# A change to a kernel

A Trainium2 kernel in raw Bass. Each change is traced through the code before it is run; then its result is given, and at the end why.

## The inputs

From the reference program:

~~~python
kernel_name = 'mk_prb_d4_jaxref_r8_773fc1'
~~~

The reference program's inputs, by name, type and shape:

~~~text
L0_attn_x: float32 [8, 256, 128]
L0_attn_Wq: float32 [128, 128]
L0_attn_Wk: float32 [128, 128]
L0_attn_Wv: float32 [128, 128]
L0_attn_Wo: float32 [128, 128]
L0_attn_bo: float32 [128]
L0_attn_Wf: float32 [8, 64]
L0_attn_bf: float32 [64]
L0_ffn_router_gate: float32 [128, 8]
L0_ffn_gate_w: float32 [8, 128, 512]
L0_ffn_up_w: float32 [8, 128, 512]
L0_ffn_down_w: float32 [8, 512, 128]
L1_attn_w_kv_down: float32 [128, 128]
L1_attn_w_kv_up: float32 [128, 2048]
L1_attn_w_q: float32 [128, 1024]
L1_attn_w_out: float32 [1024, 128]
L1_ffn_wg: float32 [128, 8]
L1_ffn_W1: float32 [8, 128, 512]
L1_ffn_b1: float32 [8, 512]
L1_ffn_W2: float32 [8, 512, 128]
L1_ffn_b2: float32 [8, 128]
L2_attn_Wq: float32 [128, 128]
L2_attn_bq: float32 [128]
L2_attn_Wk: float32 [128, 128]
L2_attn_bk: float32 [128]
L2_ffn_router_w: float32 [8, 128]
L2_ffn_w1: float32 [8, 128, 512]
L2_ffn_b1: float32 [8, 512]
L2_ffn_w2: float32 [8, 512, 128]
L2_ffn_b2: float32 [8, 128]
L3_attn_gain: float32 []
L3_attn_w_q: float32 [128, 128]
L3_attn_w_k: float32 [128, 128]
L3_attn_w_v: float32 [128, 128]
L3_attn_w_o: float32 [128, 128]
L3_ffn_W_r: float32 [128, 128]
L3_ffn_W_k: float32 [128, 128]
L3_ffn_W_v: float32 [128, 128]
L3_ffn_mu_r: float32 [128]
L3_ffn_mu_k: float32 [128]
~~~

## The kernel

This version passes the check below. Parts that the changes do not touch are left out, as marked.

~~~python
from contextlib import ExitStack, contextmanager
import numpy as np
import concourse.bass as bass
from concourse import mybir
ALU = mybir.AluOpType
ACT = mybir.ActivationFunctionType
AX = mybir.AxisListType
F32 = mybir.dt.float32
BF16 = mybir.dt.bfloat16
I32 = mybir.dt.int32
P = 128
BATCHES = 8
SEQ = 256
D = 128
TOKENS = BATCHES * SEQ
TILES = TOKENS // P
HEADS = 16
# ... lines 18 to 26 left out
HS = 64
LAG = 2
# ... lines 29 to 38 left out
    B.used_semaphores = list(handles.values())
# ... lines 40 to 47 left out
def setup(nc, I, B):
    with phase(nc, B, "setup", "x_in w_in zeroed rows_zero made ints wf_ready feat_psum feat_sbuf wt_psum wt_sbuf const") as (block, s):
        @block.sync
        def _(sp):
# ... lines 52 to 54 left out
            for half in range(2):
                sp.dma_start(B.bf_col[half * FEAT:(half + 1) * FEAT, :], columns(I["L0_attn_bf"])).then_inc(s["w_in"], 16)
# ... lines 57 to 63 left out
            for h in range(HEADS):
# ... lines 65 to 68 left out
        def _(pool):
            nc.gpsimd.memset(B.zeros[:, :], 0.0).then_inc(s["zeroed"], 1)
            nc.gpsimd.memset(B.wf_diag[:, :], 0.0).then_inc(s["zeroed"], 1)
            nc.gpsimd.memset(B.ident[:, :], 0.0).then_inc(s["made"], 1)
            nc.gpsimd.memset(B.ones[:, :], 1.0).then_inc(s["made"], 1)
            nc.gpsimd.memset(B.ident_b[:, :], 0.0).then_inc(s["made"], 1)
            nc.gpsimd.memset(B.causal_b[:, :], 0.0).then_inc(s["made"], 1)
            pool.wait_ge(s["made"], 4)
            for m in (B.ident, B.ident_b):
                nc.gpsimd.affine_select(out=m[:, :], in_=m[:, :], compare_op=ALU.not_equal, fill=1.0, base=0,
                                        pattern=[[-1, P]], channel_multiplier=1).then_inc(s["made"], 1)
            nc.gpsimd.affine_select(out=B.causal_b[:, :], in_=B.causal_b[:, :], compare_op=ALU.is_ge, fill=NEG, base=0,
                                    pattern=[[-1, P]], channel_multiplier=1).then_inc(s["made"], 1)
            v = B.same_head[:, :].rearrange("p (h j) -> p h j", j=8)
            ones = B.ones[:, :].rearrange("p (h j) -> p h j", j=8)
            nc.gpsimd.affine_select(out=v, in_=ones, compare_op=ALU.is_ge, fill=0.0, base=0,
                                    pattern=[[-8, HEADS], [0, 8]], channel_multiplier=1).then_inc(s["made"], 1)
            pool.wait_ge(s["made"], 8)
            nc.gpsimd.affine_select(out=v, in_=v, compare_op=ALU.is_ge, fill=0.0, base=7,
                                    pattern=[[8, HEADS], [0, 8]], channel_multiplier=-1).then_inc(s["made"], 1)
            pool.wait_ge(s["made"], 9)
            nc.gpsimd.tensor_copy(B.head_mask[:, :], v[:, :, 0]).then_inc(s["made"], 1)
            nc.gpsimd.iota(B.expert_m8[:, :, :], pattern=[[0, TILES], [1, EXPERTS]], base=-EXPERTS, channel_multiplier=0,
                           allow_small_or_imprecise_dtypes=True).then_inc(s["ints"], 1)
            nc.gpsimd.iota(B.int_a[:, :], pattern=[[1, P]], base=P, channel_multiplier=-1).then_inc(s["ints"], 1)
            nc.gpsimd.iota(B.int_b[:, :], pattern=[[0, 1]], base=0, channel_multiplier=1).then_inc(s["ints"], 1)
# ... lines 95 to 101 stand in the diff
            nc.gpsimd.affine_select(out=B.low_expert[:, :], in_=B.same_expert[:, :], compare_op=ALU.is_gt, fill=0.0,
                                    base=0, pattern=[[1, P]], channel_multiplier=-1).then_inc(s["ints"], 1)
        @block.vector
        def _(dve):
            dve.wait_ge(s["ints"], 3 + GATE_BITS)
            nc.vector.tensor_scalar(B.int_a[:, :], B.int_a[:, :], 7, None, ALU.bitwise_and).then_inc(s["const"], 1)
            nc.vector.tensor_scalar(B.int_b[:, :], B.int_b[:, :], 7, None, ALU.bitwise_and).then_inc(s["const"], 1)
            dve.wait_ge(s["const"], 2)
            nc.vector.tensor_scalar(B.same_expert[:, :], B.int_a[:, :], 0.0, None, ALU.is_equal).then_inc(s["const"], 1)
            nc.vector.tensor_copy(B.own_expert[:, :], B.int_b[:, :]).then_inc(s["const"], 1)
            nc.vector.tensor_copy(B.gate_bits_f[:, :], B.gate_bits[:, :]).then_inc(s["const"], 1)
            dve.wait_ge(s["made"], 9)
            nc.vector.tensor_scalar(B.not_same_head[:, :], B.same_head[:, :], -1.0, -NEG, ALU.add, ALU.mult).then_inc(s["const"], 1)
            for n in range(4):
                dve.wait_ge(s["feat_psum"], n + 1)
                w, half = (B.wqf, B.wkf)[n // 2], n % 2
                nc.vector.tensor_copy(w[:, half * 512:half * 512 + 512], B.ps[:, n % 2, :]).then_inc(s["feat_sbuf"], 1)
        @block.scalar
        def _(act):
            act.wait_ge(s["zeroed"], 1)
            for rows, cap, parts in ((B.rows0, CAP0, 4), (B.rows1, CAP1, 2), (B.rows2, CAP2, 2)):
                n = EXPERTS * cap * D // P // parts
                flat = rows.rearrange("r d -> (r d)").rearrange("(p a) -> p a", p=P)
# ... lines 125 to 127 left out
            nc.scalar.activation(B.wqt[:, :, :], B.ps[:, 2, 0:256].rearrange("p (a b) -> p a b", a=2),
                                 ACT.Copy).then_inc(s["wt_sbuf"], 1)
            act.wait_ge(s["rows_zero"], 16 * 8)
        @block.tensor
        def _(pe):
            pe.wait_ge(s["w_in"], 16 * 11)
            pe.wait_ge(s["made"], 5)
            for n, w in enumerate((B.wq0, B.wk0)):
                nc.tensor.transpose(B.ps[:, 2, n * P:(n + 1) * P], w[:, :], B.ident[:, :]).then_inc(s["wt_psum"], 1)
            pe.wait_ge(s["wt_sbuf"], 1)
            pe.wait_ge(s["wf_ready"], 16 * HEADS)
# ... lines 139 to 143 left out
def norm_and_route(nc, B, layer, cap):
    ps_t, ps_log, ps_te, ps_col = B.ps[:, 0:2, :], B.ps[:, 2, 0:P], B.ps[:, 3, 0:P], B.ps[:, 4, :]
    ps_te2 = B.ps[:, 5, 0:P]
    with phase(nc, B, f"route{layer}", "link centred squared var rstd xn xt_psum xt logits shifted exp onehot te_psum counted "
# ... lines 148 to 150 left out
        def _(act):
            def transposed(g):
                act.wait_ge(s["xt_psum"], g + 1)
                nc.scalar.activation(B.xn_t[:, g * 512:(g + 1) * 512], ps_t[:, g % 2, :], ACT.Copy).then_inc(s["xt"], 1)
# ... lines 155 to 163 left out
            if layer < 3:
                act.wait_ge(s["shifted"], 1)
                nc.scalar.activation(B.r_exp[:, :, :], B.r_a[:, :, :], ACT.Exp).then_inc(s["exp"], 1)
# ... lines 167 to 173 left out
        def _(pe):
# ... lines 175 to 193 left out
            nc.tensor.transpose(ps_te, B.r_choice[:, :, :].rearrange("p t e -> p (t e)"), B.ident[:, :]).then_inc(s["te_psum"], 1)
# ... lines 195 to 207 left out
            nc.tensor.transpose(ps_te2, B.te_slot[:, :], B.ident[:, :]).then_inc(s["slots_tok"], 1)
        @block.vector
        def _(dve):
# ... lines 211 to 217 left out
            def centre(g):
# ... lines 219 to 221 left out
                nc.vector.tensor_tensor(B.xn[:, t, :], B.x_res[:, t, :], per_tile(B.mean[:, t], D), ALU.add).then_inc(s["centred"], 1)
            def spread(g):
# ... lines 224 to 227 left out
                nc.vector.tensor_scalar(B.variance[:, t], B.variance[:, t], 1.0 / D, LN_EPS, ALU.mult, ALU.add).then_inc(s["var"], 1)
            def scale(g):
                t = group(g)
                dve.wait_ge(s["rstd"], g + 1)
                nc.vector.tensor_tensor(B.xn[:, t, :], B.xn[:, t, :], per_tile(B.rstd[:, t], D), ALU.mult).then_inc(s["xn"], 1)
# ... lines 233 to 257 left out
            if layer == 0:
# ... lines 259 to 273 left out
                with dve.Fori(0, GATE_BITS) as n:
                    bit = bass.ds(n, 1)
                    nc.vector.tensor_tensor(B.thr_try[:, :], B.thr[:, :], B.gate_bits[:, bit], ALU.bitwise_or).then_inc(s["link"], 1)
                    dve.wait_ge(s["link"], base + 3 * n + 1)
                    nc.vector.tensor_scalar(junk[:, :], te[:, :], B.thr_try[:, :].bitcast(F32), None, ALU.is_ge, ALU.add,
                                            accum_out=B.c_count[:, :]).then_inc(s["loop_cnt"], 1)
# ... lines 280 to 283 left out
                    nc.vector.tensor_tensor(B.thr[:, :], B.thr[:, :], B.thr_add[:, :], ALU.bitwise_or).then_inc(s["link"], 1)
# ... lines 285 to 287 left out
                nc.vector.tensor_scalar(keep[:, :], te[:, :], thr, None, ALU.is_gt, ALU.add,
                                        accum_out=B.c_above[:, :]).then_inc(s["counted"], 1)
# ... lines 290 to 292 left out
                nc.vector.tensor_reduce(B.c_ties[:, :], B.te_tie[:, :], AX.X, ALU.add).then_inc(s["counted"], 1)
# ... lines 294 to 306 left out
            nc.vector.tensor_reduce(B.c_kept[:, :], keep[:, :], AX.X, ALU.add).then_inc(s["counted"], 1)
# ... lines 308 to 332 left out
def linear_attention(nc, I, B):
    names = ("link scattered x_staged q_psum q_sbuf k_psum k_bias k_relu v_psum v_sbuf kv_psum kv_sbuf num_psum num_sbuf "
             "t_psum t_sbuf o_psum added w_next")
    ps = B.ps
    with phase(nc, B, "linear", names) as (block, s):
# ... lines 338 to 341 left out
        def _(act):
            with act.Fori(0, BATCHES) as b:
                act.wait_ge(s["v_psum"], b)
                act.nop()
                nc.scalar.activation(B.x_b[:, 0:SEQ], B.xn_t[:, bass.ds(b * SEQ, SEQ)], ACT.Copy).then_inc(s["x_staged"], 1)
                for j in range(4):
                    act.wait_ge(s["q_psum"], 4 * b + j + 1)
                    nc.scalar.activation(B.qf[:, 2 * j:2 * j + 2, :].rearrange("p a b -> p (a b)"), ps[:, j % 2, :], ACT.Relu,
                                         bias=B.bf_col[:, :]).then_inc(s["q_sbuf"], 1)
# ... lines 351 to 355 left out
                nc.scalar.activation(B.o_t[:, :, :].rearrange("p a b -> p (a b)"), ps[:, 7, 0:256], ACT.Copy).then_inc(s["t_sbuf"], 1)
        @block.tensor
        def _(pe):
            with pe.Fori(0, BATCHES) as b:
                pe.wait_ge(s["x_staged"], b + 1)
# ... lines 361 to 375 left out
                last.then_inc(s["v_psum"], 1)
# ... lines 377 to 392 left out
                for t in range(2):
                    last = nc.tensor.transpose(ps[:, 7, t * P:(t + 1) * P], B.o_nat[:, t, :], B.ident[:, :])
# ... lines 395 to 399 left out
                last.then_inc(s["o_psum"], 1)
        @block.vector
        def _(dve):
            with dve.Fori(0, BATCHES) as b:
                for j in range(4):
                    dve.wait_ge(s["k_psum"], 4 * b + j + 1)
                    nc.vector.tensor_tensor(B.kf[:, j // 2, (j % 2) * 512:(j % 2) * 512 + 512].rearrange("p (h f) -> p h f", f=FEAT),
                                            ps[:, 2 + j % 2, :].rearrange("p (h f) -> p h f", f=FEAT),
                                            B.bf_row[:, :].unsqueeze(1).to_broadcast([P, 8, FEAT]), ALU.add).then_inc(s["k_bias"], 1)
                dve.wait_ge(s["v_psum"], b + 1)
# ... lines 410 to 416 left out
                nc.vector.tensor_scalar(B.den[:, :], num[:, :, 8], 1e-6, None, ALU.max).then_inc(s["link"], 1)
                dve.wait_ge(s["link"], 2 * b + 1)
                nc.vector.reciprocal(B.den[:, :], B.den[:, :]).then_inc(s["link"], 1)
                dve.wait_ge(s["link"], 2 * b + 2)
                nc.vector.tensor_tensor(B.o_nat[:, :, :].rearrange("p t (h d) -> p (t h) d", d=8), num[:, :, 0:8],
                                        per_tile(B.den[:, :], 8), ALU.mult).then_inc(s["num_sbuf"], 1)
                dve.wait_ge(s["o_psum"], b + 1)
                xb = B.x_res[:, bass.ds(2 * b, 2), :]
                nc.vector.tensor_tensor(xb, xb, ps[:, 7, 256:512].rearrange("p (t d) -> p t d", d=D), ALU.add).then_inc(s["added"], 1)
        @block.sync
        def _(sp):
            for dst, src in ((B.w_kv_down[:, :], I["L1_attn_w_kv_down"]), (B.w_q[:, :], I["L1_attn_w_q"]),
                             (B.w_kv_up[:, :], I["L1_attn_w_kv_up"]), (B.w_out[:, :, :], I["L1_attn_w_out"].rearrange("(c p) d -> p c d", p=P))):
                sp.dma_start(dst, src).then_inc(s["w_next"], 16)
            sp.wait_ge(s["w_next"], 16 * 4)
def latent_attention(nc, I, B):
# ... lines 433 to 439 stand in the diff
            return (g % 2) * 2 + hh
        @block.sync
        def _(sp):
            loads = [(B.wq2[:, :], I["L2_attn_Wq"]), (B.wk2[:, :], I["L2_attn_Wk"]), (B.bq2[:, :], columns(I["L2_attn_bq"])),
                     (B.bk2[:, :], columns(I["L2_attn_bk"])), (B.bk2_row[:, :], row_on_all(I["L2_attn_bk"])),
                     (B.gain[:, :], row_on_all(I["L3_attn_gain"]))]
            loads += [(B.w3[:, n, :], w) for n, w in enumerate((I["L3_attn_w_q"], I["L3_attn_w_k"], I["L3_attn_w_v"], I["L3_attn_w_o"],
                                                                I["L3_ffn_W_r"], I["L3_ffn_W_k"], I["L3_ffn_W_v"]))]
            loads += [(B.mu[:, 0:1], columns(I["L3_ffn_mu_r"])), (B.mu[:, 1:2], columns(I["L3_ffn_mu_k"]))]
            for dst, src in loads:
                sp.dma_start(dst, src).then_inc(s["w_next"], 16)
            sp.wait_ge(s["w_next"], 16 * len(loads))
        @block.gpsimd
        def _(pool):
            scatter_rows(nc, pool, B, B.rows1, 1, EXPERTS * CAP1, s["scattered"])
        @block.tensor
        def _(pe):
            def projection(b, piece, parts):
                if piece >= 4:
                    pe.wait_ge(s["proj_a"], PIECES_A * b + piece - 3)
                bank = piece % 4
                for lo, hi, w, x in parts:
                    last = nc.tensor.matmul(ps[:, bank, lo:hi], w, x, start=True, stop=True)
                last.then_inc(s["proj_psum"], 1)
            def scores(b, g):
                n = G * b + g
# ... lines 466 to 483 stand in the diff
                                                   B.ident[:, :])
                last.then_inc(s["p_psum"], 1)
            def values(b, g):
# ... lines 487 to 506 stand in the diff
                    projection(b, 1 + c, [(i * SEQ, (i + 1) * SEQ, B.w_q[:, (2 * c + i) * P:(2 * c + i + 1) * P], x)
                                          for i in range(2)])
                pe.wait_ge(s["proj_a"], PIECES_A * b + 1)
# ... lines 510 to 603 stand in the diff
def small_head_attention(nc, B):
    ps = B.ps
    G = HEADS // 2
    SCALE = float(D) ** -0.5
    names = "link scattered x_staged proj_psum qk_sbuf v_sbuf wide s_psum maxed exped p_psum p_sbuf y_psum y_norm added scaled"
    with phase(nc, B, "small", names) as (block, s):
        def score_bank(g, hh):
            return (g % 2) * 2 + hh
        @block.gpsimd
        def _(pool):
            scatter_rows(nc, pool, B, B.rows2, 1, EXPERTS * CAP2, s["scattered"])
        @block.tensor
        def _(pe):
            def scores(b, g):
                n = G * b + g
                if g >= 2:
                    pe.wait_ge(s["exped"], n - 1)
                pe.wait_ge(s["wide"], n + 1)
                for hh in range(2):
                    for q in range(2):
                        last = nc.tensor.matmul(ps[:, score_bank(g, hh), q * SEQ:(q + 1) * SEQ],
                                                B.q_wide[:, 2 * g + hh, q * P:(q + 1) * P], B.k2_t[:, :], start=True, stop=True)
                last.then_inc(s["s_psum"], 1)
            def transposes(b, g):
                n = G * b + g
                pe.wait_ge(s["exped"], n + 1)
                pe.wait_ge(s["p_sbuf"], n)
                for hh in range(2):
                    for j in range(4):
                        last = nc.tensor.transpose(ps[:, 4 + hh, j * P:(j + 1) * P], B.p_nat[:, g % 2, hh, j * P:(j + 1) * P],
                                                   B.ident[:, :])
                last.then_inc(s["p_psum"], 1)
            def values(b, g):
                n = G * b + g
                pe.wait_ge(s["p_sbuf"], n + 1)
                if g >= 2:
                    pe.wait_ge(s["y_norm"], n - 1)
                for q in range(2):
                    for hh in range(2):
                        lo = 18 * q + 9 * hh
                        for k in range(2):
                            last = nc.tensor.matmul(ps[:, 6 + g % 2, lo:lo + 9], B.p_t[:, g % 2, hh, (2 * q + k) * P:(2 * q + k + 1) * P],
                                                    B.va0[:, k, 2 * g + hh, :], start=k == 0, stop=k == 1)
                last.then_inc(s["y_psum"], 1)
            with pe.Fori(0, BATCHES) as b:
                pe.wait_ge(s["x_staged"], b + 1)
                pe.wait_ge(s["y_norm"], G * b)
                for n, w in enumerate((B.wq2, B.wk2)):
                    nc.tensor.matmul(ps[:, 7, n * SEQ:(n + 1) * SEQ], w[:, :], B.x_b[:, 0:SEQ], start=True, stop=True)\
                        .then_inc(s["proj_psum"], 1)
                pe.wait_ge(s["exped"], G * b)
# ... lines 655 to 657 left out
                last.then_inc(s["proj_psum"], 1)
# ... lines 659 to 668 left out
        def _(act):
            act.wait_ge(s["scaled"], 1)
            with act.Fori(0, BATCHES) as b:
                act.wait_ge(s["proj_psum"], 3 * b)
                act.nop()
                nc.scalar.activation(B.x_b[:, 0:SEQ], B.xn_t[:, bass.ds(b * SEQ, SEQ)], ACT.Copy).then_inc(s["x_staged"], 1)
                act.wait_ge(s["proj_psum"], 3 * b + 2)
                nc.scalar.activation(B.q2_t[:, :], ps[:, 7, 0:SEQ], ACT.Identity, bias=B.bq2_scaled[:, :], scale=SCALE).then_inc(s["qk_sbuf"], 1)
                nc.scalar.activation(B.k2_t[:, :], ps[:, 7, SEQ:2 * SEQ], ACT.Identity, bias=B.bk2[:, :]).then_inc(s["qk_sbuf"], 1)
# ... lines 678 to 684 left out
                for g in range(G):
                    n = G * b + g
                    act.wait_ge(s["maxed"], n + 1)
                    if g >= 2:
                        act.wait_ge(s["p_psum"], n - 1)
                    for hh in range(2):
                        for q in range(2):
                            last = nc.scalar.activation(B.p_nat[:, g % 2, hh, q * SEQ:(q + 1) * SEQ],
                                                        ps[:, score_bank(g, hh), q * SEQ:(q + 1) * SEQ], ACT.Exp,
                                                        bias=B.neg_max2[:, g % 2, 2 * hh + q:2 * hh + q + 1])
                    last.then_inc(s["exped"], 1)
# ... lines 696 to 698 left out
        def _(dve):
            nc.vector.tensor_scalar(B.bq2_scaled[:, :], B.bq2[:, :], SCALE, None, ALU.mult).then_inc(s["scaled"], 1)
            with dve.Fori(0, BATCHES) as b:
                dve.wait_ge(s["proj_psum"], 3 * b + 3)
# ... lines 703 to 705 left out
                for g in range(G + LAG + 1):
                    if g < G:
                        n = G * b + g
                        dve.wait_ge(s["s_psum"], n + 1)
                        bank = ps[:, score_bank(g, 0):score_bank(g, 0) + 2, :].rearrange("p a (q k) -> p (a q) k", k=SEQ)
                        nc.vector.tensor_reduce(B.neg_max2[:, g % 2, :], bank, AX.X, ALU.max, negate=True).then_inc(s["maxed"], 1)
                    if LAG <= g < G + LAG:
                        n = G * b + g - LAG
                        dve.wait_ge(s["p_psum"], n + 1)
                        if g - LAG >= 2:
                            dve.wait_ge(s["y_psum"], n - 1)
                        nc.vector.tensor_copy(B.p_t[:, (g - LAG) % 2, :, :], ps[:, 4:6, :]).then_inc(s["p_sbuf"], 1)
                    if g > LAG:
                        n = G * b + g - LAG - 1
                        k = g - LAG - 1
                        dve.wait_ge(s["y_psum"], n + 1)
                        y = ps[:, 6 + k % 2, 0:36].rearrange("p (t h d) -> p t h d", t=2, d=9)
                        dve.wait_ge(s["y_norm"], n)
                        nc.vector.reciprocal(B.rden[:, :, :], y[:, :, :, 8]).then_inc(s["link"], 1)
                        dve.wait_ge(s["link"], n + 1)
                        nc.vector.tensor_tensor(B.o_nat[:, :, :].rearrange("p t (h d) -> p t h d", d=8)[:, :, 2 * k:2 * k + 2, :],
                                                y[:, :, :, 0:8], B.rden[:, :, :].unsqueeze(3).to_broadcast([P, 2, 2, 8]),
                                                ALU.mult).then_inc(s["y_norm"], 1)
                dve.wait_ge(s["y_norm"], G * (b + 1))
                xb = B.x_res[:, bass.ds(2 * b, 2), :]
                nc.vector.tensor_tensor(xb, xb, B.o_nat[:, :, :], ALU.add).then_inc(s["added"], 1)
                dve.wait_ge(s["added"], b + 1)
def layer3_weights(nc, B):
    ps = B.ps
    with phase(nc, B, "weights3", "squared summed rooted link normed t_psum t_sbuf") as (block, s):
        @block.scalar
        def _(act):
            for n in range(4):
                nc.scalar.activation(B.squares[:, 0, n * P:(n + 1) * P], B.w3[:, n, :], ACT.Square).then_inc(s["squared"], 1)
            act.wait_ge(s["summed"], 1)
            nc.scalar.activation(B.w_norm[:, :], B.w_norm[:, :], ACT.Sqrt, scale=1.0 / D).then_inc(s["rooted"], 1)
            for n in range(2):
                act.wait_ge(s["t_psum"], n + 1)
                m = 4 if n == 0 else 3
                nc.scalar.activation(B.w3_t[:, 4 * n:4 * n + m, :].rearrange("p a b -> p (a b)"), ps[:, n, 0:m * P],
                                     ACT.Copy).then_inc(s["t_sbuf"], 1)
        @block.vector
        def _(dve):
# ... lines 749 to 754 left out
            nc.vector.tensor_reduce(B.w_norm[:, :], B.squares[:, 0, :].rearrange("p (n d) -> p n d", d=D), AX.X, ALU.add).then_inc(s["summed"], 1)
# ... lines 756 to 762 left out
            nc.vector.tensor_tensor(B.w3[:, 0:4, :], B.w3[:, 0:4, :], per_tile(B.w_norm[:, :], D), ALU.mult).then_inc(s["normed"], 1)
        @block.tensor
        def _(pe):
            pe.wait_ge(s["normed"], 1)
# ... lines 767 to 770 left out
def channel_attention_and_mix(nc, B, out):
    ps = B.ps
    names = ("x_staged qk_psum v_psum squared summed rooted link qk_norm v_sbuf s_psum shifted exped a_ready at_psum at_sbuf "
             "ot_psum ot_sbuf out_psum mixed_pre mixed r_psum k_psum tanhed k_relu k_sq kv_psum stored added")
    with phase(nc, B, "channel", names) as (block, s):
        @block.sync
        def _(sp):
            with sp.Fori(0, BATCHES) as b:
                sp.wait_ge(s["added"], b + 1)
# ... lines 780 to 783 left out
        def _(pool):
            with pool.Fori(0, BATCHES) as b:
                pool.wait_ge(s["x_staged"], b + 1)
                for n in range(2):
                    nc.gpsimd.tensor_tensor(B.mix_pre[:, n, :], B.x_b[:, 0:SEQ], B.mu[:, 2 + n:3 + n].to_broadcast([P, SEQ]), ALU.mult).then_inc(s["mixed_pre"], 1)
# ... lines 789 to 791 left out
        def _(act):
            with act.Fori(0, BATCHES) as b:
                act.wait_ge(s["v_psum"], b)
                act.wait_ge(s["mixed"], 2 * b)
                act.nop()
                nc.scalar.activation(B.x_b[:, 1:SEQ + 1], B.xn_t[:, bass.ds(b * SEQ, SEQ)], ACT.Copy).then_inc(s["x_staged"], 1)
                act.wait_ge(s["qk_psum"], b + 1)
                nc.scalar.activation(B.squares[:, 0, :], ps[:, 0, :], ACT.Square).then_inc(s["squared"], 1)
                act.wait_ge(s["v_psum"], b + 1)
                nc.scalar.activation(B.v3_t[:, :], ps[:, 1, 0:SEQ], ACT.Copy).then_inc(s["v_sbuf"], 1)
# ... lines 802 to 805 left out
                act.wait_ge(s["summed"], b + 1)
                nc.scalar.activation(B.qk_len[:, :], B.qk_len[:, :], ACT.Sqrt, scale=1.0 / 8).then_inc(s["rooted"], 1)
                act.wait_ge(s["shifted"], b + 1)
                nc.scalar.activation(B.a_nat[:, :], B.a_nat[:, :], ACT.Exp, bias=B.a_max[:, :], scale=SEQ ** -0.5,
                                     accum_out=B.a_sum[:, :]).then_inc(s["exped"], 1)
                act.wait_ge(s["at_psum"], b + 1)
                nc.scalar.activation(B.a_t[:, :], ps[:, 2, P:2 * P], ACT.Copy).then_inc(s["at_sbuf"], 1)
                act.wait_ge(s["ot_psum"], b + 1)
                nc.scalar.activation(B.o3_t[:, :], ps[:, 3, 0:SEQ], ACT.Copy).then_inc(s["ot_sbuf"], 1)
# ... lines 815 to 823 left out
                nc.tensor.matmul(ps[:, 1, 0:SEQ], B.w3_t[:, 2, :], B.x_b[:, 1:SEQ + 1], start=True, stop=True).then_inc(s["v_psum"], 1)
# ... lines 825 to 850 left out
        def _(dve):
            LINKS = 9
            with dve.Fori(0, BATCHES) as b:
# ... lines 854 to 882 left out
                xb, xn = B.x_res[:, bass.ds(2 * b, 2), :], B.xn[:, bass.ds(2 * b, 2), :]
# ... lines 884 to 889 left out
                nc.vector.tensor_tensor(xb, xb, B.o_nat[:, :, :], ALU.add).then_inc(s["added"], 1)
def experts(nc, I, B, layer, cap, rows_n, rows, outs):
    tiles = cap // rows_n
    gated = layer == 0
    half = cap // 2 if gated else cap
    names = ("w0 w1 xe0 xe1 b0 b1 xt_psum0 xt_psum1 xt h_psum h_act h y_psum0 y_psum1 y y_out0 y_out1 bt_psum bt bcol b_in")
    ps = B.ps
# ... lines 897 to 901 left out
    with phase(nc, B, f"experts{layer}", names) as (block, s):
        w_in, xe_in, b_in2 = (s["w0"], s["w1"]), (s["xe0"], s["xe1"]), (s["b0"], s["b1"])
        xt_psum, y_psum, y_out = (s["xt_psum0"], s["xt_psum1"]), (s["y_psum0"], s["y_psum1"]), (s["y_out0"], s["y_out1"])
# ... lines 905 to 908 left out
        def _(sp):
            if not gated:
                sp.dma_start(B.b_rows[:, :], b_up.rearrange("e (c p) -> (e c) p", p=P)).then_inc(s["b_in"], 16)
            with sp.Fori(0, EXPERTS // 2) as i:
                for k in range(2):
# ... lines 914 to 917 left out
                    sp.wait_ge(y_psum[k], i)
# ... lines 919 to 922 left out
                    if not gated:
                        sp.wait_ge(y_out[k], 16 * i)
                        sp.dma_start(B.b_down[:, k, :], b_down[bass.ds(e, 1)].broadcast_to([P, D])).then_inc(b_in2[k], 16)
        @block.tensor
        def _(pe):
            if not gated:
                pe.wait_ge(s["b_in"], 16)
                nc.tensor.transpose(ps[:, 2, 0:EXPERTS * FCH], B.b_rows[:, :], B.ident[0:32, 0:32]).then_inc(s["bt_psum"], 1)
                pe.wait_ge(s["bt"], 1)
            with pe.Fori(0, EXPERTS // 2) as i:
                for k in range(2):
# ... lines 934 to 942 left out
                    for m in range(steps):
                        c, a = (m // 2, (m % 2) * half) if gated else (m, 0)
                        bank = 2 + (m % 2) * 2 if gated else 2 + m % 2
# ... lines 946 to 957 left out
                    last.then_inc(y_psum[k], 1)
        @block.scalar
        def _(act):
            with act.Fori(0, EXPERTS // 2) as i:
                for k in range(2):
                    n = 2 * i + k
                    if gated:
                        for m in range(steps):
                            act.wait_ge(s["h_psum"], steps * n + m + 1)
                            act.wait_ge(s["h"], steps * n + max(m - 1, 0))
                            nc.scalar.activation(B.h_gate[:, m % 2, 0:half], ps[:, 2 + (m % 2) * 2, 0:half], ACT.Silu).then_inc(s["h_act"], 1)
                    else:
                        act.wait_ge(s["bcol"], n + 1)
                        act.wait_ge(y_psum[1 - k], i + k)
                        for m in range(steps):
                            act.wait_ge(s["h_psum"], steps * n + m + 1)
                            nc.scalar.activation(B.h_t[:, m, 0:cap], ps[:, 2 + m % 2, 0:cap], ACT.Gelu,
                                                 bias=B.b_up[:, k, m:m + 1]).then_inc(s["h"], 1)
        @block.vector
        def _(dve):
# ... lines 978 to 981 left out
            with dve.Fori(0, EXPERTS // 2) as i:
                for k in range(2):
# ... lines 984 to 989 left out
                    if gated:
                        dve.wait_ge(y_psum[1 - k], i + k)
                        for m in range(steps):
                            c, a = m // 2, (m % 2) * half
                            dve.wait_ge(s["h_act"], steps * n + m + 1)
                            nc.vector.tensor_tensor(B.h_t[:, c, a:a + half], ps[:, 3 + (m % 2) * 2, 0:half],
                                                    B.h_gate[:, m % 2, 0:half], ALU.mult).then_inc(s["h"], 1)
                    dve.wait_ge(y_psum[k], i + 1)
# ... lines 998 to 1045 left out
def build(nc, I, out):
    with ExitStack() as ctx:
        B = Buffers()
        B.used_semaphores = []
        def sb(name, shape, dt=F32):
            return ctx.enter_context(nc.sbuf_tensor(name, shape, dt))
        B.ps = ctx.enter_context(nc.psum_tensor("ps", [P, 8, 512], F32))
        B.x_res = sb("x_res", [P, TILES, D])
        B.xn = sb("xn", [P, TILES, D])
        B.xn_t = sb("xn_t", [P, TOKENS])
        B.ident = sb("ident", [P, P])
        B.ones = sb("ones", [P, P])
        B.same_head = sb("same_head", [P, P])
        B.not_same_head = sb("not_same_head", [P, P])
        B.same_expert = sb("same_expert", [P, P])
        B.low_expert = sb("low_expert", [P, P])
        B.bo_row = sb("bo_row", [P, P])
        B.te_val = sb("te_val", [P, P])
        B.te_keep = sb("te_keep", [P, P])
        B.te_junk = sb("te_junk", [P, P])
        B.te_tie = sb("te_tie", [P, P])
        B.te_rank = sb("te_rank", [P, P])
        B.te_slot = sb("te_slot", [P, P])
        B.wq0 = sb("wq0", [P, P])
        B.wk0 = sb("wk0", [P, P])
        B.wv0 = sb("wv0", [P, P])
        B.wo0 = sb("wo0", [P, P])
        B.ident_b = sb("ident_b", [P, P], BF16)
        B.causal_b = sb("causal_b", [P, P], BF16)
        B.router = sb("router", [P, 3, EXPERTS])
        B.bf_col = sb("bf_col", [P, 1])
        B.bf_row = sb("bf_row", [P, FEAT])
        B.wqf = sb("wqf", [P, HEADS * FEAT])
        B.wkf = sb("wkf", [P, HEADS * FEAT])
        B.wqt = sb("wqt", [P, 2, P])
        B.head_mask = sb("head_mask", [P, HEADS])
        B.expert_m8 = sb("expert_m8", [P, TILES, EXPERTS])
        B.r_a = sb("r_a", [P, TILES, EXPERTS])
        B.r_exp = sb("r_exp", [P, TILES, EXPERTS])
        B.r_prob = sb("r_prob", [P, TILES, EXPERTS])
        B.r_choice = sb("r_choice", [P, TILES, EXPERTS])
        B.r_one = sb("r_one", [P, 2, TILES, EXPERTS])
        B.int_a = sb("int_a", [P, P], I32)
        B.int_b = sb("int_b", [P, 1], I32)
        B.own_expert = sb("own_expert", [P, 1])
        B.gate_bits = sb("gate_bits", [P, GATE_BITS], I32)
        B.gate_bits_f = sb("gate_bits_f", [P, GATE_BITS])
        B.half_neg = sb("half_neg", [P, TILES])
        B.mean = sb("mean", [P, TILES])
        B.variance = sb("variance", [P, TILES])
        B.rstd = sb("rstd", [P, TILES])
        B.v_a = sb("v_a", [P, TILES])
        B.v_b = sb("v_b", [P, TILES])
        B.squares = sb("squares", [P, 2, 512])
        B.gate = sb("gate", [P, 2, TILES])
        B.to_slot = sb("to_slot", [P, 2, TILES], I32)
        B.from_slot = sb("from_slot", [P, 2, TILES], I32)
        B.c_count = sb("c_count", [P, 1])
        B.c_above = sb("c_above", [P, 1])
        B.c_ties = sb("c_ties", [P, 1])
        B.c_kept = sb("c_kept", [P, 1])
        B.c_room = sb("c_room", [P, 1])
        B.c_start = sb("c_start", [P, 1])
        B.thr = sb("thr", [P, 1], I32)
        B.thr_try = sb("thr_try", [P, 1], I32)
        B.thr_add = sb("thr_add", [P, 1], I32)
        B.x_b = sb("x_b", [P, SEQ + 1])
        B.va0 = sb("va0", [P, 2, HEADS, 9])
        B.kv0 = sb("kv0", [P, PAIRS, 18])
        B.den = sb("den", [P, 2 * HEADS])
        B.o_nat = sb("o_nat", [P, 2, D])
        B.o_t = sb("o_t", [P, 2, D])
        B.w_kv_down = sb("w_kv_down", [P, P])
        B.w_kv_up = sb("w_kv_up", [P, 2 * HEADS * HS])
        B.w_q = sb("w_q", [P, HEADS * HS])
        B.w_out = sb("w_out", [P, 8, D])
# ... lines 1122 to 1129 stand in the diff
        B.rden = sb("rden", [P, 2, 2])
        B.p_t = sb("p_t", [P, 2, 2, 512])
        B.wq2 = sb("wq2", [P, P])
        B.wk2 = sb("wk2", [P, P])
        B.bk2_row = sb("bk2_row", [P, P])
        B.bq2 = sb("bq2", [P, 1])
        B.bk2 = sb("bk2", [P, 1])
        B.bq2_scaled = sb("bq2_scaled", [P, 1])
        B.q2_t = sb("q2_t", [P, SEQ])
        B.k2_t = sb("k2_t", [P, SEQ])
        B.neg_max2 = sb("neg_max2", [P, 2, 4])
        B.gain = sb("gain", [P, 1])
        B.gain_s = sb("gain_s", [P, 1])
        B.w3 = sb("w3", [P, 7, D])
        B.w3_t = sb("w3_t", [P, 7, D])
        B.mu = sb("mu", [P, 4])
        B.w_norm = sb("w_norm", [P, 4])
        B.mix_pre = sb("mix_pre", [P, 2, SEQ])
        B.mix = sb("mix", [P, 2, SEQ])
        B.k_act = sb("k_act", [P, SEQ])
        B.r_gate = sb("r_gate", [P, SEQ])
        B.v3_t = sb("v3_t", [P, SEQ])
        B.qk_len = sb("qk_len", [P, 4 * HEADS])
        B.qk = sb("qk", [P, 2, SEQ])
        B.a_nat = sb("a_nat", [P, P])
        B.a_t = sb("a_t", [P, P])
        B.a_max = sb("a_max", [P, 1])
        B.a_sum = sb("a_sum", [P, 1])
        B.o3_t = sb("o3_t", [P, SEQ])
        B.xe = sb("xe", [P, 2, 5, D])
        B.xe_t = sb("xe_t", [P, CAP0])
        B.h_t = sb("h_t", [P, FCH, CAP0])
        B.h_gate = sb("h_gate", [P, 2, CAP0 // 2])
        B.w_up = sb("w_up", [P, 2, 2, FF])
        B.w_down = sb("w_down", [P, 2, FCH, D])
        B.ye = sb("ye", [P, 2, 5, D])
        B.b_rows = sb("b_rows", [EXPERTS * FCH, P])
        B.b_cols = sb("b_cols", [P, EXPERTS * FCH])
        B.b_up = sb("b_up", [P, 2, FCH])
        B.b_down = sb("b_down", [P, 2, D])
        arena = sb("arena", [P, 2 * TILES * D])
        B.qf = arena[:, 0:PAIRS * SEQ].rearrange("p (a b) -> p a b", a=PAIRS)
        B.kf = arena[:, PAIRS * SEQ:PAIRS * SEQ + 2 * HEADS * FEAT].rearrange("p (a b) -> p a b", a=2)
        B.q_wide = arena[:, :].rearrange("p (h q) -> p h q", h=HEADS)
        B.back = arena[:, :].rearrange("p (k t d) -> p k t d", k=2, t=TILES)
        B.zeros = B.q_t[:, :, :].rearrange("p a b -> p (a b)")[:, 0:1536]
        B.wf_diag = B.y_nat[:, 0, :]
        def slots(name, cap):
            return nc.dram_tensor(name, [EXPERTS * cap, D], F32, kind="Internal").ap()
        B.rows0 = slots("rows0", CAP0)
        B.rows1 = slots("rows1", CAP1)
        B.rows2 = slots("rows2", CAP2)
        B.outs0 = slots("outs0", CAP0)
        B.outs1 = slots("outs1", CAP1)
        B.outs2 = slots("outs2", CAP2)
# ... lines 1185 to 1227 left out
~~~

## The check

Each version is built for the chip and then run in the instruction-level simulator with its race detector on. The run must end, and the outputs must be finite and agree with the reference within bounds. A version can fail by a data race, a semaphore race, a deadlock, NaN or inf, wrong values, a read of memory that it has not written, or a refusal by the build. The simulator fills memory that was never written with NaN and refuses most reads of bytes that still belong to an earlier tile. The race detector takes semaphore waits and drains, with what follows from them, as order. Queue order serves between TensorE's matmuls and transposes, except in the row-tile case below; on another engine it does not order a compute instruction's write after an earlier compute instruction's read, whatever the distance. It also counts as data races, when nothing orders them, two engines on one PSUM bank and 32-partition quadrant, reads included; two matmuls from different row tiles of one tiling mode into one bank and quadrant; and two Pool instructions in which different Q7 cores both read or both write the same 16 partitions, the cores being counted from each operand's start partition. A wait on an engine's compute instruction covers its earlier compute instructions. Most reads of SBUF or PSUM bytes last written under another tensor's name are refused, padding included.

## Change 1, to the kernel above

~~~diff
--- before.py
+++ after.py
@@ -95,7 +95,6 @@
             for n in range(GATE_BITS):
                 nc.gpsimd.memset(B.gate_bits[:, n:n + 1], 1 << (GATE_BITS - 1 - n)).then_inc(s["ints"], 1)
             nc.gpsimd.memset(B.va0[:, :, :, 8:9], 1.0).then_inc(s["ints"], 1)
-            nc.gpsimd.memset(B.v_nat[:, :, :, HS:HS + 1], 1.0).then_inc(s["ints"], 1)
             nc.gpsimd.memset(B.kv0[:, :, :], 0.0).then_inc(s["ints"], 1)
             nc.gpsimd.memset(B.half_neg[:, :], -0.5).then_inc(s["ints"], 1)
             pool.wait_ge(s["const"], 3)
@@ -433,7 +432,7 @@
     ps = B.ps
     G = HEADS // 2
     PIECES_A, PIECES_V = 9, 4
-    names = ("link scattered x_staged proj_psum proj_a proj_v s_psum maxed exped p_psum p_sbuf y_psum y_norm yt_psum yt_sbuf "
+    names = ("scattered x_staged proj_psum proj_a v_psum proj_v s_psum maxed exped p_psum p_sbuf summed normed y_psum y_sbuf "
              "o_psum added w_next")
     with phase(nc, B, "latent", names) as (block, s):
         def score_bank(g, hh):
@@ -466,18 +465,20 @@
                 if g >= 2:
                     pe.wait_ge(s["exped"], n - 1)
                 for hh in range(2):
-                    h = 2 * g + hh
                     rows = slice(HS * hh, HS * hh + HS)
                     bank = ps[:, score_bank(g, hh), :]
-                    for q, lo, hi in ((0, 0, P), (1, P, 3 * P)):
-                        nc.tensor.matmul(bank[:, lo:hi], B.q_t[rows, g, q * P:(q + 1) * P], B.k_t[rows, g, 0:hi - lo],
-                                         start=True, stop=False)
-                        last = nc.tensor.matmul(bank[:, hi - P:hi], B.ident_b[:, :], B.causal_b[:, :], start=False, stop=True)
+                    for q, lo, keys in ((1, 0, SEQ), (0, SEQ, P)):
+                        nc.tensor.matmul(bank[:, lo:lo + keys], B.q_t[rows, g, q * P:(q + 1) * P], B.k_t[rows, g, 0:keys],
+                                         start=q == 1, stop=False)
+                    last = nc.tensor.matmul(bank[:, P:3 * P].rearrange("p (a k) -> p a k", a=2), B.ident_b[:, :],
+                                            B.causal_b[:, :].unsqueeze(1).to_broadcast([P, 2, P]), start=False, stop=True)
                 last.then_inc(s["s_psum"], 1)
             def transposes(b, g):
                 n = G * b + g
-                pe.wait_ge(s["exped"], n + 1)
+                pe.wait_ge(s["normed"], n + 1)
                 pe.wait_ge(s["p_sbuf"], n)
+                if g == 0:
+                    pe.wait_ge(s["proj_v"], PIECES_V * b + 2)
                 for hh in range(2):
                     for j in range(3):
                         last = nc.tensor.transpose(ps[:, 4 + hh, j * P:(j + 1) * P], B.p_nat[:, g % 2, hh, j * P:(j + 1) * P],
@@ -487,20 +488,27 @@
                 n = G * b + g
                 pe.wait_ge(s["p_sbuf"], n + 1)
                 if g >= 2:
-                    pe.wait_ge(s["y_norm"], n - 1)
+                    pe.wait_ge(s["y_sbuf"], n - 1)
+                else:
+                    pe.wait_ge(s["proj_v"], PIECES_V * (b + 1))
                 for hh in range(2):
                     h = 2 * g + hh
-                    y = ps[:, 6 + g % 2, :]
-                    lo = 65 * hh
-                    nc.tensor.matmul(y[:, lo:lo + 65], B.p_t[:, g % 2, hh, 0:P], B.v_nat[:, 0, h, :], start=True, stop=True)
-                    lo += 130
-                    nc.tensor.matmul(y[:, lo:lo + 65], B.p_t[:, g % 2, hh, P:2 * P], B.v_nat[:, 0, h, :], start=True, stop=False)
-                    last = nc.tensor.matmul(y[:, lo:lo + 65], B.p_t[:, g % 2, hh, 2 * P:3 * P], B.v_nat[:, 1, h, :],
-                                            start=False, stop=True)
+                    y = ps[HS * hh:HS * hh + HS, 6 + g % 2, :]
+                    p = B.p_t[:, g % 2, hh, :]
+                    nc.tensor.matmul(y[:, 0:SEQ].rearrange("p (a q) -> p a q", a=2), B.v_nat[:, 0, h, :],
+                                     p[:, 0:4 * P].rearrange("p (a q) -> p a q", a=4)[:, 0:3:2, :], start=True, stop=False)
+                    last = nc.tensor.matmul(y[:, 0:P], B.v_nat[:, 1, h, :], p[:, P:2 * P], start=False, stop=True)
                 last.then_inc(s["y_psum"], 1)
+            def v_projection(b, c):
+                t, half = c // 2, c % 2
+                if c == 2:
+                    pe.wait_ge(s["added"], b)
+                nc.tensor.matmul(ps[:, 4 + c, :], B.latent[:, t * P:(t + 1) * P],
+                                 B.w_kv_up[:, HEADS * HS + 512 * half:HEADS * HS + 512 * half + 512],
+                                 start=True, stop=True).then_inc(s["v_psum"], 1)
             with pe.Fori(0, BATCHES) as b:
                 pe.wait_ge(s["x_staged"], b + 1)
-                pe.wait_ge(s["yt_sbuf"], 4 * b)
+                pe.wait_ge(s["exped"], G * b)
                 x = B.x_b[:, 0:SEQ]
                 projection(b, 0, [(0, SEQ, B.w_kv_down[:, :], x)])
                 for c in range(4):
@@ -510,94 +518,95 @@
                 for c in range(4):
                     projection(b, 5 + c, [(i * SEQ, (i + 1) * SEQ, B.w_kv_up[:, (2 * c + i) * P:(2 * c + i + 1) * P], B.latent[:, :])
                                           for i in range(2)])
-                for c in range(4):
-                    t, half = c // 2, c % 2
-                    projection(b, 9 + c, [(0, 512, B.latent[:, t * P:(t + 1) * P],
-                                           B.w_kv_up[:, HEADS * HS + 512 * half:HEADS * HS + 512 * half + 512])])
                 pe.wait_ge(s["proj_a"], PIECES_A * (b + 1))
-                pe.wait_ge(s["proj_v"], PIECES_V * (b + 1))
-                pe.wait_ge(s["added"], b)
                 for g in range(G + LAG + 1):
                     if g < G:
                         scores(b, g)
+                    if g < 3:
+                        v_projection(b, g)
                     if LAG <= g < G + LAG:
                         transposes(b, g - LAG)
+                    if g == 2:
+                        v_projection(b, 3)
                     if g > LAG:
                         values(b, g - LAG - 1)
-                pe.wait_ge(s["y_norm"], G * (b + 1))
-                for q in range(4):
-                    t, half = q // 2, q % 2
-                    for c in range(4):
-                        last = nc.tensor.transpose(ps[:, q, c * P:(c + 1) * P],
-                                                   B.y_nat[:, t, (4 * half + c) * P:(4 * half + c + 1) * P], B.ident[:, :])
-                    last.then_inc(s["yt_psum"], 1)
                 for t in range(2):
-                    pe.wait_ge(s["yt_sbuf"], 4 * b + 2 * t + 2)
                     for c in range(8):
-                        last = nc.tensor.matmul(ps[:, 6, t * P:(t + 1) * P], B.y_t[:, t, c, :], B.w_out[:, c, :],
+                        pe.wait_ge(s["y_sbuf"], G * b + c + 1)
+                        last = nc.tensor.matmul(ps[:, 6, t * P:(t + 1) * P], B.y_t[:, 1 - t, c, :], B.w_out[:, c, :],
                                                 start=c == 0, stop=c == 7)
                 last.then_inc(s["o_psum"], 1)
         @block.scalar
         def _(act):
             with act.Fori(0, BATCHES) as b:
-                act.wait_ge(s["proj_psum"], 13 * b)
+                act.wait_ge(s["proj_psum"], PIECES_A * b)
                 act.nop()
                 nc.scalar.activation(B.x_b[:, 0:SEQ], B.xn_t[:, bass.ds(b * SEQ, SEQ)], ACT.Copy).then_inc(s["x_staged"], 1)
-                act.wait_ge(s["proj_psum"], 13 * b + 1)
+                act.wait_ge(s["proj_psum"], PIECES_A * b + 1)
+                act.wait_ge(s["v_psum"], PIECES_V * b)
                 nc.scalar.activation(B.latent[:, :], ps[:, 0, 0:SEQ], ACT.Copy).then_inc(s["proj_a"], 1)
-                for piece in range(1, 9):
-                    act.wait_ge(s["proj_psum"], 13 * b + piece + 1)
+                for piece in range(1, PIECES_A):
+                    act.wait_ge(s["proj_psum"], PIECES_A * b + piece + 1)
                     dst, c, scale = (B.q_t, piece - 1, HS ** -0.5) if piece < 5 else (B.k_t, piece - 5, 1.0)
                     nc.scalar.activation(dst[:, 2 * c:2 * c + 2, :].rearrange("p a b -> p (a b)"), ps[:, piece % 4, :], ACT.Copy,
                                          scale=scale).then_inc(s["proj_a"], 1)
-                for g in range(G):
-                    n = G * b + g
-                    act.wait_ge(s["maxed"], n + 1)
-                    if g >= 2:
-                        act.wait_ge(s["p_psum"], n - 1)
-                    for hh in range(2):
-                        for q, lo, hi in ((0, 0, P), (1, P, 3 * P)):
-                            last = nc.scalar.activation(B.p_nat[:, g % 2, hh, lo:hi], ps[:, score_bank(g, hh), lo:hi], ACT.Exp,
-                                                        bias=B.neg_max[:, g % 2, q, hh:hh + 1])
-                    last.then_inc(s["exped"], 1)
-                for q in range(4):
-                    t, half = q // 2, q % 2
-                    act.wait_ge(s["yt_psum"], 4 * b + q + 1)
-                    nc.scalar.activation(B.y_t[:, t, 4 * half:4 * half + 4, :].rearrange("p a b -> p (a b)"), ps[:, q, :],
-                                         ACT.Copy).then_inc(s["yt_sbuf"], 1)
+                for g in range(G + LAG + 1):
+                    if g < G:
+                        n = G * b + g
+                        act.wait_ge(s["maxed"], n + 1)
+                        if g >= 2:
+                            act.wait_ge(s["p_psum"], n - 1)
+                        for hh in range(2):
+                            for q, lo, hi in ((1, 0, SEQ), (0, SEQ, 3 * P)):
+                                last = nc.scalar.activation(B.p_nat[:, g % 2, hh, lo:hi], ps[:, score_bank(g, hh), lo:hi], ACT.Exp,
+                                                            bias=B.neg_max[:, g % 2, q, hh:hh + 1],
+                                                            accum_out=B.p_sum[:, g % 2, q, hh:hh + 1])
+                        last.then_inc(s["exped"], 1)
+                    if g > LAG:
+                        k = g - LAG - 1
+                        act.wait_ge(s["y_psum"], G * b + k + 1)
+                        if k == 0:
+                            act.wait_ge(s["o_psum"], b)
+                        nc.scalar.activation(B.y_t[:, :, k, :], ps[:, 6 + k % 2, 0:SEQ].rearrange("p (t q) -> p t q", t=2),
+                                             ACT.Copy).then_inc(s["y_sbuf"], 1)
         @block.vector
         def _(dve):
+            def v_copy(b, c):
+                t, half = c // 2, c % 2
+                dve.wait_ge(s["v_psum"], PIECES_V * b + c + 1)
+                nc.vector.tensor_copy(B.v_nat[:, t, 8 * half:8 * half + 8, :],
+                                      ps[:, 4 + c, :].rearrange("p (h d) -> p h d", d=HS)).then_inc(s["proj_v"], 1)
             with dve.Fori(0, BATCHES) as b:
-                for c in range(4):
-                    t, half = c // 2, c % 2
-                    dve.wait_ge(s["proj_psum"], 13 * b + 10 + c)
-                    nc.vector.tensor_copy(B.v_nat[:, t, 8 * half:8 * half + 8, 0:HS],
-                                          ps[:, (9 + c) % 4, :].rearrange("p (h d) -> p h d", d=HS)).then_inc(s["proj_v"], 1)
-                for g in range(G + LAG + 1):
+                for g in range(G + LAG):
                     if g < G:
                         n = G * b + g
                         dve.wait_ge(s["s_psum"], n + 1)
                         bank = ps[:, score_bank(g, 0):score_bank(g, 0) + 2, :]
-                        nc.vector.tensor_reduce(B.neg_max[:, g % 2, 0, :], bank[:, :, 0:P], AX.X, ALU.max, negate=True)
-                        nc.vector.tensor_reduce(B.neg_max[:, g % 2, 1, :], bank[:, :, P:3 * P], AX.X, ALU.max,
+                        nc.vector.tensor_reduce(B.neg_max[:, g % 2, 1, :], bank[:, :, 0:SEQ], AX.X, ALU.max, negate=True)
+                        nc.vector.tensor_reduce(B.neg_max[:, g % 2, 0, :], bank[:, :, SEQ:3 * P], AX.X, ALU.max,
                                                 negate=True).then_inc(s["maxed"], 1)
+                    if g < 2:
+                        v_copy(b, g)
+                    if 1 <= g <= G:
+                        k = g - 1
+                        dve.wait_ge(s["exped"], G * b + k + 1)
+                        nc.vector.reciprocal(B.p_sum[:, k % 2, :, :], B.p_sum[:, k % 2, :, :]).then_inc(s["summed"], 1)
+                        dve.wait_ge(s["summed"], G * b + k + 1)
+                        for hh in range(2):
+                            for q, lo, hi in ((1, 0, SEQ), (0, SEQ, 3 * P)):
+                                p = B.p_nat[:, k % 2, hh, lo:hi]
+                                last = nc.vector.tensor_scalar(p, p, B.p_sum[:, k % 2, q, hh:hh + 1], None, ALU.mult)
+                        last.then_inc(s["normed"], 1)
+                    if g == 2:
+                        v_copy(b, 2)
                     if LAG <= g < G + LAG:
-                        n = G * b + g - LAG
-                        dve.wait_ge(s["p_psum"], n + 1)
-                        if g - LAG >= 2:
-                            dve.wait_ge(s["y_psum"], n - 1)
-                        nc.vector.tensor_copy(B.p_t[:, (g - LAG) % 2, :, 0:3 * P], ps[:, 4:6, 0:3 * P]).then_inc(s["p_sbuf"], 1)
-                    if g > LAG:
-                        n = G * b + g - LAG - 1
-                        k = g - LAG - 1
-                        dve.wait_ge(s["y_psum"], n + 1)
-                        y = ps[:, 6 + k % 2, 0:260].rearrange("p (t h d) -> p t h d", t=2, d=65)
-                        dve.wait_ge(s["y_norm"], n)
-                        nc.vector.reciprocal(B.rden[:, :, :], y[:, :, :, HS]).then_inc(s["link"], 1)
-                        dve.wait_ge(s["link"], n + 1)
-                        nc.vector.tensor_tensor(B.y_nat[:, :, :].rearrange("p t (h d) -> p t h d", d=HS)[:, :, 2 * k:2 * k + 2, :],
-                                                y[:, :, :, 0:HS], B.rden[:, :, :].unsqueeze(3).to_broadcast([P, 2, 2, HS]),
-                                                ALU.mult).then_inc(s["y_norm"], 1)
+                        k = g - LAG
+                        dve.wait_ge(s["p_psum"], G * b + k + 1)
+                        if k >= 2:
+                            dve.wait_ge(s["y_psum"], G * b + k - 1)
+                        nc.vector.tensor_copy(B.p_t[:, k % 2, :, 0:3 * P], ps[:, 4:6, 0:3 * P]).then_inc(s["p_sbuf"], 1)
+                    if g == 2:
+                        v_copy(b, 3)
                 dve.wait_ge(s["o_psum"], b + 1)
                 xb = B.x_res[:, bass.ds(2 * b, 2), :]
                 nc.vector.tensor_tensor(xb, xb, ps[:, 6, 0:SEQ].rearrange("p (t d) -> p t d", d=D), ALU.add).then_inc(s["added"], 1)
@@ -1122,8 +1131,9 @@
         B.latent = sb("latent", [P, SEQ])
         B.q_t = sb("q_t", [P, 8, SEQ])
         B.k_t = sb("k_t", [P, 8, SEQ])
-        B.v_nat = sb("v_nat", [P, 2, HEADS, HS + 1])
+        B.v_nat = sb("v_nat", [P, 2, HEADS, HS])
         B.neg_max = sb("neg_max", [P, 2, 2, 2])
+        B.p_sum = sb("p_sum", [P, 2, 2, 2])
         B.p_nat = sb("p_nat", [P, 2, 2, 512])
         B.y_nat = sb("y_nat", [P, 2, HEADS * HS])
         B.y_t = sb("y_t", [P, 2, 8, P])
~~~

### Trace

1. Hunks in the diff's order.
- Setup: one Pool memset of `B.v_nat[..., HS:HS+1]` and its `ints` increment are removed.
- Names: `link`, `yt_psum` and `yt_sbuf` go. `v_psum`, `summed`, `normed` and `y_sbuf` come.
- Scores: query tile 1 moves to columns 0:256 and tile 0 to 256:384 of banks 0-3, with one mask matmul over 128:384.
- Transposes: wait on `normed`, and on `proj_v` at g == 0.
- Values: output is now transposed, on partitions 64*hh in bank 6 + g%2. `v_projection` uses banks 4 to 7.
- PE loop: V projections are interleaved, the y transposes are gone, and the output matmuls into bank 6 wait on `y_sbuf`.
- ACT: `latent` also waits on `v_psum`. The exps gain `accum_out`, and y is copied from PSUM to `y_t`.
- DVE: `v_copy`, reciprocal and scaling of `p_nat`. The old y normalisation is gone.
- Buffers: `v_nat` loses a column and `p_sum` is added (32 bytes per partition), so `v_nat` shrinks by more than `p_sum` grows.

2. Does the lost `ints` increment starve a wait? DVE waits for `3 + GATE_BITS`, met by three iotas and GATE_BITS memsets, all ahead of the removed line. Column HS of `v_nat` no longer exists and `v_copy` writes all of `HS` for every head. Closed.

3. Scores flags. For q=1 the matmul writes 0:256 with `start=q == 1`, which clears the bank's bits. For q=0 it writes 256:384 with start False onto clear bits, so it overwrites. The mask matmul adds over 128:384, that is q=1's keys 128-255 and q=0's keys 0-127, which are the two diagonal blocks. The Trainium skill's PSUM page allows exactly this: the first flag once, then disjoint columns. hh=0 and hh=1 use different row tiles but different banks. The moving operand, 2 x 128 with a zero step, is 256 columns of bf16 beside a bf16 identity. Closed.

4. Projection banks 0-3. At batch b PE waits `exped >= 8b`, so all earlier exps have read these banks, and DVE's reduces precede them through `maxed`. Piece 4 waits `proj_a >= 9b+1`, which frees bank 0. `proj_a >= 9(b+1)` precedes scores. `x_b` is rewritten after `proj_psum >= 9b`, and `latent` after `v_psum >= 4b`, so its V readers are done. Closed.

5. V projections. Banks 4 and 5 at g=0,1: the previous `values(b-1, 7)` waited `p_sbuf >= 8b`, so DVE's last read of `ps[:, 4:6]` is over. Bank 6 at g=2 waits `added >= b`. Bank 7 was read by ACT for k=7, and the previous output loop waited `y_sbuf >= 8b` at c=7. `transposes(b,0)` waits `proj_v >= 4b+2`, and `values` for g=0,1 waits `proj_v >= 4b+4`. Closed.

6. Can the order deadlock? Batch 0:
- PE g=0: scores 0, V0. g=1: scores 1, V1. g=2: scores 2 (`exped >= 1`), V2, transposes 0 (`normed >= 1`, `proj_v >= 2`), V3.
- DVE g=0: reduce, copy V0. g=1: reduce, copy V1, normalise 0. g=2: reduce 2, normalise 1 (`exped >= 2`), copy V2, `p_t` 0 (`p_psum >= 1`), copy V3.
- ACT exp 2 needs `p_psum >= 1`, which needs only normalise 0.
- PE g=3: scores 3 (`exped >= 2`), transposes 1, values 0 (`p_sbuf >= 1`, `proj_v >= 4`). ACT then copies y0.
- Last trips: DVE ends at g=9 with k=7. PE and ACT end at g=10 with k=7.
Each wait is fed by earlier work. Closed.

7. `p_sum`, `p_nat` and `neg_max` slots. ACT exp g waits `p_psum >= n-1`, so transposes of g-2 are done, and these waited `normed`, which covers DVE's use of `p_sum`. Reciprocal waits `exped`, and scaling waits `summed`. DVE's `neg_max` write for g follows `s_psum`, and PE had waited `exped >= n-1`. For g=0,1 the previous batch is covered by PE's wait for `exped >= 8b` for `neg_max`, and by ACT's wait on `maxed`, behind DVE's on `s_psum`, for `p_nat` and `p_sum`. Four accumulators go to four distinct columns. Closed.

8. Values arithmetic. `p_t` blocks are 0 = q1/keys 0, 1 = q1/keys 1, 2 = q0/keys 0. The slice `0:3:2` takes blocks 0 and 2 against V tile 0, giving columns 0:128 for q1 and 128:256 for q0. The second matmul adds block 1 with V tile 1 to 0:128. Block 3 is never read. hh selects partitions 0-63 or 64-127, which are separate quadrants, so the second head's start flag does not clear the first's. `y_t[:, 1 - t, c]` undoes the swap, and partition 64*hh+d of chunk c is head 2c+hh, matching `w_out`. Values close.

9. Bank 6 at the end of the batch. `values(b,6)` writes `ps[..., 6, 0:256]`. ACT reads it for k=6, at its g=9, and only then brings `y_sbuf` to 8b+7. PE goes on to `values(b,7)` in bank 7, which waits `pe.wait_ge(s["y_sbuf"], n - 1)`, that is 8b+6: copies k=0 to 5 are done and k=6 is not covered.
Then the output loop at t=0, c=0 does `pe.wait_ge(s["y_sbuf"], G * b + c + 1)`, value 8b+1, already met, and writes `ps[:, 6, 0:P]` with start=True. Waits for c=1..5 are 8b+2..8b+6, also met. Only c=6 asks for 8b+7. Six matmuls thus write columns 0:128 of bank 6 with nothing placing ACT's read of k=6 before them.

10. Does another path order it? `p_sbuf >= 8b+8` comes from DVE's k=7 copy, which waited `p_psum` 8b+8 and `y_psum` 8b+6. `p_psum` 8b+8 goes back through `normed` to `exped` 8b+8, issued by ACT at g=7, before its k=6 copy at g=9. So no chain includes that copy. ACT's wait on `y_psum` 8b+7 orders only the values write before the read. The removed `y_norm >= G*(b+1)` wait was what once stood before the bank 6 output matmuls. The race stands, from batch 0 on, on the same bytes, and it is a same-bank pair of engines too. The skill's PSUM page says such a pair raises an error and is not arbitrated.

11. Remaining places. `y_t` reuse: ACT at k=0 waits `o_psum >= b`. For k=7, bank 7 is not touched by the output. DVE's residual add reads bank 6 after `o_psum`. `v_nat` is overwritten only after a `v_psum` increment that follows the prior values. All closed.

12. Weighing. The one fault is the output matmul at c=0 into bank 6 against ACT's copy of y for k=6. It is unordered on every schedule, and a real overlap would also corrupt head pair 6. The race detector should meet it in the first batch of the latent phase, before any comparison of outputs. No build refusal or stall was found ahead of it. The forecast is a data race.

Verdict before the run: it fails with a data race (chance of passing: 4 in 100).

### Result

The version failed with a data race.

~~~text
PsumBankConflict: PSUM bank conflict (core 0): PE WRITE(ps) and the earlier Activation READ(ps) both use PSUM bank 6, partitions 0-31, and nothing orders them: the earlier instruction is Activation instruction #220 and engine PE is only synchronized with Activation instructions through #219.
Prior Instruction I-2103 : ACT Activation wait:S[latent_y_psum]>=R[Activation_tmp_2080] out=[dt.float32@y_t_set+768:[[2048, 128], [1024, 2], [1, 128]]] in=[dt.float32@ps_set+3072:[[4096, 128], [1, 256]], 0, 1, 0] func=ActivationFunctionType.Copy  update:S[latent_y_sbuf]++1
Current Instruction I-1935 :  PE Matmult wait:S[latent_y_sbuf]>=R[PE_tmp_1754] out=[dt.float32@ps_set+3072:[[4096, 128], [1, 128]]] in=[dt.float32@w_out_set:[[1024, 128], [1, 128]], dt.float32@y_t_set+1024:[[2048, 128], [1, 128]]] start_tensor_calc=True stop_tensor_calc=False tile_size=(128, 128) tile_position=(0, 0) 
~~~

## Trying a fix

Steps 9 and 10 found it. Activation I-2103 (#220) reads `ps_set+3072`, bank 6, and writes `y_t_set+768`, so k=6; PE I-1935, t=0 and c=0, is synchronized only through #219. A repair must make PE wait for `y_sbuf` 8b+7 before that first matmul.

~~~diff
--- before.py
+++ after.py
@@ -533,5 +533,5 @@
                 for t in range(2):
                     for c in range(8):
-                        pe.wait_ge(s["y_sbuf"], G * b + c + 1)
+                        pe.wait_ge(s["y_sbuf"], G * b + max(c + 1, G - 1))
                         last = nc.tensor.matmul(ps[:, 6, t * P:(t + 1) * P], B.y_t[:, 1 - t, c, :], B.w_out[:, c, :],
                                                 start=c == 0, stop=c == 7)
~~~

With G = 8 the first output matmul waits for 8b+7, which counts the k=6 copy; c=7 still asks for 8b+8. ACT's k=6 copy needs only `values(b, 6)`, issued before this loop, so the stronger wait cannot close a cycle. Bank 7 is not written here. What remains is a second fault after batch 0's end: reuse of banks 6 and 7 in the next batch, or wrong values. The trace's waits cover that reuse, so a pass is likely. Chance of passing: 91 in 100.

The patched version passed the check.

The pass confirms in the simulator that waiting for 8b+7 before c=0 orders the write after the read; the patched version was not run on a chip. It cures the fault and gives up the overlap of the first six output matmuls with that copy. "Needs only `values(b, 6)`" is true of its printed wait: in ACT's order all eight exps come before it too, and PE work ahead of the loop feeds them. The "must" in the try is too strong: putting the output into a bank whose earlier accesses PE has already waited for, with waits to match for that bank's next use, would also remove this fault.

## Why change 1 failed

The deciding rule, that two engines on one PSUM bank and quadrant need an order, is in the check and on the Trainium skill's PSUM page. In the original kernel `pe.wait_ge(s["y_norm"], G * (b + 1))` stood before any output matmul and covered every earlier read of that bank. The page reports wrong reads and an error on collision, and here the bytes overlap too, so the results on a chip could be wrong; not run.

The trace in hindsight. Step 1 leaves `y_norm` out of the names that go, though step 10 counts its wait as removed. Step 6 says that `p_psum >= 1` "needs only normalise 0"; transposes 0 also waits for `proj_v >= 2`, which DVE's copies of V0 and V1 give ahead of normalise 0, so no cycle follows. Steps 9 and 10 decided the case and hold: the first showed that the waits stop short, the second closed the side path through `p_sbuf`. The patched version keeps the new score flags, the interleaved V projections, the normalisation and the transposed values, so its pass settles for the simulator the doubts closed in steps 3 and 5 to 8, the wait for `added` at c == 2 included.

To carry over. When a barrier for a whole batch is replaced by waits per chunk, check the first access to each reused PSUM bank and quadrant against every earlier access there by another engine, reads included and whether or not the bytes are the same, because a wait on a chunk's data covers only the copies up to that chunk.
